# A change to a kernel

A Trainium2 kernel in raw Bass. Each change is traced through the code before it is run; then its result is given, and at the end why.

## The inputs

From the reference program:

~~~python
kernel_name = 'mk_xattn_seq_d2_seqx_r4_93c8c7'
~~~

The reference program's inputs, by name, type and shape:

~~~text
x: float32 [4, 512, 320]
ctx_768: float32 [4, 1601, 192]
L0_xattn_n1_g: float32 [320]
L0_xattn_n1_b: float32 [320]
L0_xattn_q1: float32 [320, 320]
L0_xattn_k1: float32 [320, 320]
L0_xattn_v1: float32 [320, 320]
L0_xattn_o1_w: float32 [320, 320]
L0_xattn_o1_b: float32 [320]
L0_xattn_n2_g: float32 [320]
L0_xattn_n2_b: float32 [320]
L0_xattn_q2: float32 [320, 320]
L0_xattn_k2: float32 [192, 320]
L0_xattn_v2: float32 [192, 320]
L0_xattn_o2_w: float32 [320, 320]
L0_xattn_o2_b: float32 [320]
L0_xattn_n3_g: float32 [320]
L0_xattn_n3_b: float32 [320]
L0_xattn_ff_w1: float32 [320, 2560]
L0_xattn_ff_b1: float32 [2560]
L0_xattn_ff_w2: float32 [1280, 320]
L0_xattn_ff_b2: float32 [320]
L1_xattn_n1_g: float32 [320]
L1_xattn_n1_b: float32 [320]
L1_xattn_q1: float32 [320, 320]
L1_xattn_k1: float32 [320, 320]
L1_xattn_v1: float32 [320, 320]
L1_xattn_o1_w: float32 [320, 320]
L1_xattn_o1_b: float32 [320]
L1_xattn_n2_g: float32 [320]
L1_xattn_n2_b: float32 [320]
L1_xattn_q2: float32 [320, 320]
L1_xattn_k2: float32 [192, 320]
L1_xattn_v2: float32 [192, 320]
L1_xattn_o2_w: float32 [320, 320]
L1_xattn_o2_b: float32 [320]
L1_xattn_n3_g: float32 [320]
L1_xattn_n3_b: float32 [320]
L1_xattn_ff_w1: float32 [320, 2560]
L1_xattn_ff_b1: float32 [2560]
L1_xattn_ff_w2: float32 [1280, 320]
L1_xattn_ff_b2: float32 [320]
~~~

## The kernel

This version passes the check below.

~~~python
from contextlib import ExitStack
import concourse.bass as bass
from concourse import mybir
F32 = mybir.dt.float32
F32R = mybir.dt.float32r
ALU = mybir.AluOpType
ACT = mybir.ActivationFunctionType
AX_X = mybir.AxisListType.X
P = 128
B, T, D = 4, 512, 320
L = 2
J, C = 1601, 192
H, DH = 20, 16
F = 4 * D
EPS = 1e-5
HG = 4
G = H // HG
TT = T // P
KC = 3
DC = [(c * P, min(P, D - c * P)) for c in range(KC)]
CC = C // 2
JP = J + 1
JT = (J + P - 1) // P
FM = F // P
N = L * B
STACK = {"q": (0, 1, 0), "k": (0, 0, 1)}
STACK_ROW = (0, DH, 3 * DH)
MAX_ROW = 2 * DH
ROWS = 4 * DH
SPLIT_RING = 3
VROW = H * (DH + 1)
CHUNKS = [(0, 402), (402, 400), (802, 400), (1202, 400)]
TC_CHUNKS = [(k, min(k + 4, JT)) for k in range(0, JT, 4)]
KEY_ROWS = {"S": [P] * TT, "C": [min(P, J - k * P) for k in range(JT)]}
UNITS = {"S": [(p, q, 0, 0, T) for p in range(HG // 2) for q in range(TT)],
         "C": [(p, q, c, n, cols) for p in range(HG // 2) for q in range(TT) for c, (n, cols) in enumerate(CHUNKS)]}
STAGE = {"n1": (0, 2), "n2": (0, 2), "n3": (0, 2), "gelu": (0, 1),
         "t1": (KC, 1), "t2": (KC, 1), "t3": (KC, 1), "q1": (KC, 3), "k1": (KC, 3), "q2": (KC, 3), "v1": (TT, 2),
         "o1": (TT, 3), "o2": (TT, 3), "tc": (2 * len(TC_CHUNKS), 1), "k2": (KC * len(CHUNKS), 2), "v2": (JT, 1),
         "g": (FM, 3), "a": (FM, 3), "ff2": (TT, 5)}
LN_STAGES = ("n1", "n2", "n3")
def quanta(stage):
    fills, each = STAGE[stage]
    return max(fills, 1) * each
def stages_beside(kind, i):
    if kind == "S":
        if i == 0:
            return [], [], [("n1", 1), ("t1", 1), ("q1", 1), ("k1", 1), ("tc", 0), ("k2", 0)]
        if i == 1:
            return [("v1", 1)], [("o1", 0), ("n2", 0), ("t2", 0), ("q2", 0), ("v2", 0)], []
        return [("v2", i - 1)], [(s, i - 2) for s in ("o2", "n3", "t3", "g", "gelu")], []
    if i == N - 1:
        return [("v2", i)], [(s, i - 1) for s in ("o2", "n3", "t3", "g", "gelu", "a", "ff2")], []
    now = [("a", i - 1), ("ff2", i - 1)] if i else []
    then = [("n1", i + 2)] if i + 2 < N else []
    then += [("o1", i + 1), ("tc", i + 1)]
    then += [("t1", i + 2)] if i + 2 < N else []
    then += [("n2", i + 1)]
    then += [(s, i + 2) for s in ("q1", "k1", "v1")] if i + 2 < N else []
    then += [(s, i + 1) for s in ("t2", "q2", "k2")]
    return ([], [], now + then) if i else ([], then, [])
PHASES = [("S", 0), ("S", 1)]
for _i in range(N - 2):
    PHASES += [("C", _i), ("S", _i + 2)]
PHASES += [("C", N - 2), ("C", N - 1)]
BEFORE = [(s, 0) for s in ("n1", "t1", "q1", "k1", "v1")]
BEHIND = [(s, N - 1) for s in ("o2", "n3", "t3", "g", "gelu", "a", "ff2")]
ORDER = BEFORE + [s for kind, i in PHASES for part in stages_beside(kind, i) for s in part] + BEHIND
assert len(set(ORDER)) == len(ORDER) and len(ORDER) == N * len(STAGE)
FILL0, LN0, SPLIT0 = {}, {}, {}
_fills = _splits = 0
for _s, _i in ORDER:
    FILL0[_s, _i] = _fills
    _fills += STAGE[_s][0]
    if _s in ("n1", "n2", "n3"):
        LN0[_s, _i] = len(LN0)
    if _s in ("q1", "k1", "q2", "k2"):
        SPLIT0[_s, _i] = _splits
        _splits += STAGE[_s][0]
def filled(stage, i):
    return FILL0[stage, i] + STAGE[stage][0]
USES = {"a": {"q1": "qkv1", "k1": "qkv1", "v1": "qkv1", "ff2": "ff_w2"}, "o": {"o1": 0, "o2": 1}, "q2": {"q2": 0},
        "kv2": {"k2": 0, "v2": 0}, "b1": {"n1": 0, "n3": 2}, "b2": {"n2": 1}}
LOAD_BEHIND, LOADED = {}, {}
for _w, _of in USES.items():
    _held = _user = None
    _count = 0
    for _s, _i in ORDER:
        if _s in _of:
            if (_of[_s], _i // B) != _held:
                _held, _count = (_of[_s], _i // B), _count + 1
                LOAD_BEHIND.setdefault(_user, []).append((_w, _of[_s], _i // B))
            LOADED[_w, _s, _i] = 16 * _count
            _user = (_s, _i)
class Group:
    def __init__(self, n, kind, i, g, step0, unit0):
        self.n, self.kind, self.i, self.g, self.par = n, kind, i, g, n % 2
        self.rows, self.units = KEY_ROWS[kind], UNITS[kind]
        self.kt, self.keys = len(self.rows), T if kind == "S" else JP
        self.step0, self.unit0 = step0, unit0
        self.end = step0 + self.kt
GROUPS = []
for _kind, _i in PHASES:
    for _g in range(G):
        _q = GROUPS[-1] if GROUPS else None
        GROUPS.append(Group(len(GROUPS), _kind, _i, _g, _q.end if _q else 0, _q.unit0 + len(_q.units) if _q else 0))
STEP = [(q, k) for q in GROUPS for k in range(q.kt)]
LAST_OF = {(q.kind, q.i): q for q in GROUPS}
def shares(total, parts):
    return [total * (k + 1) // parts - total * k // parts for k in range(parts)]
BEATS, QUANTA, UNITS_AT, TURN_AT = {}, {}, {}, {}
for _kind, _i in PHASES:
    _own = [q for q in GROUPS if (q.kind, q.i) == (_kind, _i)]
    _second, _behind, _any = (sum(quanta(s) for s, _ in part) for part in stages_beside(_kind, _i))
    _rest = _behind or _any
    _weights = [1] * G
    if _kind == "S":
        _weights = [2, 2, 2, 2, 6] if _i != 1 else [3, 3, 3, 1, 3]
    elif _i == N - 2:
        _weights = [1, 1, 1, 1, 0]
    _sum = 0
    for _q, _w in zip(_own, _weights):
        _next = GROUPS[_q.n + 1] if _q.n + 1 < len(GROUPS) else None
        _per = 8 if _kind == "S" and _next and _next.kind == "C" else 4
        _n = BEATS[_q.n] = _per * _q.kt
        _part = _rest * (_sum + _w) // sum(_weights) - _rest * _sum // sum(_weights)
        _sum += _w
        if _q.g == 0 and _behind:
            QUANTA[_q.n] = [0] * _per + shares(_second, _per) + [0] * _per + shares(_part, _n - 3 * _per)
        else:
            QUANTA[_q.n] = shares(_part, _n)
        if _next:
            _from, _to = (7, _n - 5) if _kind == "C" else (4, _n - 3)
            UNITS_AT[_q.n] = [0] * _from + shares(len(_next.units), _to - _from) + [0] * (_n - _to)
            TURN_AT[_q.n] = _n - 2
        else:
            UNITS_AT[_q.n], TURN_AT[_q.n] = [0] * _n, None
def blocks_kernel(nc, x, ctx_in, w, out):
    es = ExitStack()
    with es:
        def sb(name, shape, dt=F32):
            return es.enter_context(nc.sbuf_tensor(name, shape, dt))
        def sem(name):
            return es.enter_context(nc.semaphore(name))
        w_a = sb("w_a", [P, FM * D])
        w3 = w_a[:, 0:3 * KC * D].rearrange("p (i c n) -> p i c n", i=3, c=KC)
        wff2 = w_a[:, :].rearrange("p (m n) -> p m n", m=FM)
        wo = sb("wo", [P, G, D])
        w_q2 = sb("w_q2", [P, KC, D])
        w_kv2 = sb("w_kv2", [CC, 2, 2, D])
        brow = sb("brow", [P, 2, D])
        gcol = sb("gcol", [P, L, 3, 2, KC])
        b1col = sb("b1col", [P, L, 2, FM])
        wsq = {"q1": w3[:, 0], "k1": w3[:, 1], "v1": w3[:, 2], "q2": w_q2}
        X = sb("X", [P, B, TT, D])
        hT = sb("hT", [P, KC, T])
        stats = sb("stats", [P, TT, 6])
        mv = sb("mv", [P, 2, TT, 2])
        rstd = sb("rstd", [P, 2, 2, TT])
        cT_all = sb("cT", [P, 2, JP])
        cT, MXT = cT_all[0:CC], cT_all[CC:CC + 2 * HG, 0, 0:T]
        OA = {"S": sb("OA1", [P, G, T]), "C": sb("OA2", [P, G, T])}
        V = {"S": sb("V1", [P, TT * VROW + DH]), "C": sb("V2", [P, JT * VROW + DH])}
        KS = sb("KS", [P, 2, 2, JP], F32R)
        QS = sb("QS", [P, 2, 2, T], F32R)
        ET = sb("ET", [P, 2, HG, T])
        OU = sb("OU", [P, T])
        SH = sb("SH", [P, T])
        SUMS = sb("SUMS", [2 * 32, 2, 32])
        mx = sb("mx", [P, TT, HG, len(CHUNKS)])
        nm = sb("nm", [P, TT, HG])
        MS = sb("MS", [P, TT, 16], F32R)
        MS8 = MS[:, :, 0:2 * HG].rearrange("p t (h s) -> p t h s", s=2)
        uT = sb("uT", [P, FM * T])
        CT = uT[:, 0:JT * C].rearrange("p (k c) -> p k c", k=JT)
        WH = uT[:, 8 * T:10 * T].rearrange("p (a n) -> p a n", a=2)
        HN = uT[:, 5 * T:5 * T + TT * D].rearrange("p (t n) -> p t n", t=TT)
        wff1 = sb("wff1", [P, 2, KC, P])
        WS = sb("WS", [P, 2, 2, KC, P], F32R)
        HS = sb("HS", [P, 2, KC, T], F32R)
        HS_flat = HS[:, :, :, :].rearrange("p s c n -> p (s c) n")
        ident = sb("ident", [P, P])
        identr = sb("identr", [P, P], F32R)
        minus_half = sb("minus_half", [P, TT])
        pd = [es.enter_context(nc.psum_tensor(f"pd{i}", [P, 2, 512], F32)) for i in range(2)]
        pr = [es.enter_context(nc.psum_tensor(f"pr{i}", [P, 512], F32)) for i in range(2)]
        po = es.enter_context(nc.psum_tensor("po", [P, 512], F32))
        pf = es.enter_context(nc.psum_tensor("pf", [P, 512], F32))
        scr = {(k, i): nc.dram_tensor(f"scr_{k}_{i}", (H, ROWS, JP if k == "k2" else T), F32, kind="Internal").ap()
               for k in ("q1", "k1", "q2", "k2") for i in range(2)}
        inverses = nc.dram_tensor("inverses", (HG, T), F32, kind="Internal").ap()
        def high_tile(j, rows, cols):
            return HS_flat[0:rows, 2 * (j % SPLIT_RING), 0:cols]
        def low_tile(j, rows, cols):
            return HS_flat[0:rows, 2 * (j % SPLIT_RING) + 1, 0:cols]
        def whole_tile(j, rows, cols):
            return WH[0:rows, j % 2, 0:cols]
        def values(q, k, m, h):
            at = k * VROW + (q.g * HG + h) * (DH + 1)
            return V[q.kind][0:m, at:at + 32]
        zeroed = sem("zeroed")
        consts = sem("consts")
        identr_set = sem("identr_set")
        scratch_set = [sem(f"scratch_set{i}") for i in range(2)]
        x_in = sem("x_in")
        small_in = sem("small_in")
        w_in = {k: sem("w_in_" + k) for k in USES}
        ctx_in_sem = sem("ctx_loaded")
        wff1_in = [sem(f"wff1_in{i}") for i in range(2)]
        w_high = sem("w_high")
        w_low = sem("w_low")
        h_high = sem("h_high")
        h_low = sem("h_low")
        fill_ready = sem("fill_ready")
        fill_free = sem("fill_free")
        low_done = sem("low_done")
        stored = [sem(f"stored{i}") for i in range(SPLIT_RING)]
        stats_done = sem("stats_done")
        mean_done = sem("mean_done")
        var_done = sem("var_done")
        rstd_done = sem("rstd_done")
        norm_done = sem("norm_done")
        bias_done = sem("bias_done")
        gelu_done = sem("gelu_done")
        staged = [sem(f"staged{i}") for i in range(2)]
        unit_ready = sem("unit_ready")
        unit_free = sem("unit_free")
        max_steps = sem("max_steps")
        turned = sem("turned")
        max_copied = sem("max_copied")
        max_placed = sem("max_placed")
        score_ready = sem("score_ready")
        score_free = sem("score_free")
        weighed = sem("weighed")
        sums_out = sem("sums_out")
        sums_placed = sem("sums_placed")
        inverted = sem("inverted")
        inverse_stored = sem("inverse_stored")
        inverse_spread = sem("inverse_spread")
        divided = sem("divided")
        x_stored = sem("x_stored")
        block = es.enter_context(nc.Block())
        ZEROED = 3
        CONSTS = 6
        KEY_JOBS = [(c, n, cols) for n, cols in CHUNKS for c in range(KC)]
        ROW_JOBS = [(c, 0, T) for c in range(KC)]
        def jobs(stage):
            return KEY_JOBS if stage == "k2" else ROW_JOBS
        def chunk_no(stage, i, m):
            return i * 2 * FM + (0 if stage == "g" else FM) + m
        def chunk_fill(cc):
            i, c = divmod(cc, 2 * FM)
            return FILL0["g" if c < FM else "a", i] + c % FM
        def turn_of(q, beat):
            return GROUPS[q.n + 1] if beat == TURN_AT[q.n] else None
        def first_unit(q, beat):
            return sum(UNITS_AT[q.n][:beat])
        def behind(q, k, r, per, step, place):
            return GROUPS[q.n - 1] if q.n and k == step and r == {"middle": per // 2, "end": per - 1}[place] else None
        def weighed_at(q, k):
            s = q.step0 + k - 1
            return (s, *STEP[s]) if s >= 0 else None
        @block.sync
        def _(sp):
            def load_weights(which, what, l):
                if which == "a" and what == "qkv1":
                    sp.dma_start(w3, w["qkv1"][l]).then_inc(w_in["a"], 16)
                elif which == "a":
                    sp.dma_start(wff2, w["ff_w2"][l]).then_inc(w_in["a"], 16)
                elif which == "o":
                    sp.dma_start(wo[:, :, :], w["o"][l][:, what]).then_inc(w_in["o"], 16)
                elif which == "q2":
                    sp.dma_start(w_q2[:, :, :], w["q2"][l]).then_inc(w_in["q2"], 16)
                elif which == "kv2":
                    sp.dma_start(w_kv2[:, :, :, :], w["kv2"][l]).then_inc(w_in["kv2"], 16)
                else:
                    sp.dma_start(brow[:, what % 2, :], w["biases"][l:l + 1, what * D:(what + 1) * D].partition_broadcast(P)
                                 ).then_inc(w_in[which], 16)
            def load_context(i):
                full = (JT - 1) * P
                sp.dma_start(CT[:, 0:JT - 1, :], ctx_in[i % B, 0:full, :].rearrange("(t p) c -> p t c", p=P)
                             ).then_inc(ctx_in_sem, 16)
                sp.dma_start(CT[0:J - full, JT - 1, :], ctx_in[i % B, full:J, :]).then_inc(ctx_in_sem, 16)
            def load_chunk(cc):
                i, c = divmod(cc, 2 * FM)
                side, m = (1, c) if c < FM else (0, c - FM)
                if cc >= 2:
                    sp.wait_ge(w_low, cc - 1)
                sp.dma_start(wff1[:, cc % 2, :, :],
                             w["ff_w1"][i // B, m].rearrange("p (c v n) -> p c v n", c=KC, v=2)[:, :, side, :]
                             ).then_inc(wff1_in[cc % 2], 16)
            def store_split(stage, i, f):
                j, (c, n0, cols) = SPLIT0[stage, i] + f, jobs(stage)[f]
                r, m = DC[c]
                sp.wait_ge(low_done, j + 1)
                for s, part in enumerate(STACK[stage[0]]):
                    tile = (low_tile if part else high_tile)(j, m, cols).bitcast(F32)
                    sp.dma_start(scr[stage, i % 2][r // DH:(r + m) // DH, STACK_ROW[s]:STACK_ROW[s] + DH, n0:n0 + cols],
                                 tile).then_inc(stored[j % SPLIT_RING], 16)
            def beside():
                for stage, i in ORDER:
                    fills, each = STAGE[stage]
                    if stage == "n3":
                        for cc in (chunk_no("g", i, 0), chunk_no("g", i, 1)):
                            load_chunk(cc)
                    for f in range(max(fills, 1)):
                        for y in range(each):
                            if y == each - 1 and stage in ("q1", "k1", "q2", "k2"):
                                store_split(stage, i, f)
                            if y == each - 1 and stage in ("g", "a") and chunk_no(stage, i, f) + 2 < (i + 1) * 2 * FM:
                                load_chunk(chunk_no(stage, i, f) + 2)
                            yield
                    for which, what, l in LOAD_BEHIND.get((stage, i), []):
                        if which[0] == "b":
                            sp.wait_ge(bias_done, TT * (LN0[stage, i] + 1))
                        else:
                            sp.wait_ge(fill_ready, filled(stage, i))
                        load_weights(which, what, l)
                    if stage == "tc" and i == 0:
                        sp.wait_ge(fill_ready, filled(stage, i))
                        load_context(1)
                    if stage == "ff2" and i + 2 < N:
                        sp.wait_ge(fill_ready, filled(stage, i))
                        load_context(i + 2)
                    if stage == "ff2" and i // B == L - 1:
                        sp.wait_ge(fill_free, filled(stage, i))
                        sp.dma_start(out[i % B].rearrange("(t p) d -> p t d", p=P), X[:, i % B, :, :]
                                     ).then_inc(x_stored, 16)
            def stage_group(q):
                if q.n >= 2:
                    sp.wait_ge(score_ready, HG * GROUPS[q.n - 2].end)
                if q.g == 0:
                    kinds = ("q1", "k1") if q.kind == "S" else ("q2", "k2")
                    through = max(SPLIT0[k, q.i] + STAGE[k][0] for k in kinds)
                    for s in range(SPLIT_RING):
                        sp.wait_ge(stored[s], 48 * ((through - s + SPLIT_RING - 1) // SPLIT_RING))
                qs, ks = (scr[k + ("1" if q.kind == "S" else "2"), q.i % 2] for k in "qk")
                heads = slice(q.g * HG, q.g * HG + HG)
                sp.dma_start(KS[:, q.par, :, 0:q.keys].bitcast(F32), ks[heads].rearrange("(b e) r n -> (e r) b n", e=2)
                             ).then_inc(staged[q.par], 16)
                sp.dma_start(QS[:, q.par, :, :].bitcast(F32), qs[heads].rearrange("(b e) r n -> (e r) b n", e=2)
                             ).then_inc(staged[q.par], 16)
            def place_maxima(q):
                sp.wait_ge(max_copied, q.n + 1)
                for h in range(HG):
                    row = 64 * (h % 2) + MAX_ROW
                    sp.dma_start(QS[row:row + 2, q.par, h // 2, :].bitcast(F32), MXT[2 * h:2 * h + 2, :]
                                 ).then_inc(max_placed, 16)
            def place_sums(q):
                sp.wait_ge(sums_out, q.n + 1)
                for h in range(HG):
                    row = 32 * h + DH
                    sp.dma_start(SUMS[DH * h:DH * h + DH, 0, :], OU[row:row + 1, :].rearrange("o (a n) -> o a n", a=DH)
                                 ).then_inc(sums_placed, 16)
            def store_inverses(q):
                sp.wait_ge(inverted, q.n + 1)
                sp.dma_start(inverses.rearrange("h (a n) -> (h a) n", n=32), SUMS[:, 1, :]).then_inc(inverse_stored, 16)
            def spread_inverses(q):
                sp.wait_ge(inverse_stored, 16 * (q.n + 1))
                for h in range(HG):
                    sp.dma_start(SH[32 * h:32 * h + DH, :], inverses[h:h + 1, :].partition_broadcast(DH)
                                 ).then_inc(inverse_spread, 16)
            for b in range(B):
                sp.dma_start(X[:, b, :, :], x[b].rearrange("(t p) d -> p t d", p=P)).then_inc(x_in, 16)
                if b == 0:
                    for which, what, l in LOAD_BEHIND[None]:
                        if which in ("a", "b1"):
                            load_weights(which, what, l)
                    for l in range(L):
                        sp.dma_start(gcol[:, l, :, :, :], w["gains"][l]).then_inc(small_in, 16)
                        sp.dma_start(b1col[:, l, :, :], w["ff_b1"][l]).then_inc(small_in, 16)
            sp.wait_ge(consts, CONSTS)
            sp.wait_ge(zeroed, ZEROED)
            for p in range(2):
                for k in ("q", "k"):
                    for which in ("1", "2"):
                        to = scr[k + which, p]
                        n = to.shape[2]
                        ones = ET[0:2, :, :, :].rearrange("p (o a) h n -> p o (a h n)", o=1)
                        zeros = ET[32:32 + DH, :, :, :].rearrange("p (o a) h n -> p o (a h n)", o=1)
                        for r, src, rows in ((MAX_ROW, zeros, DH),) if k == "q" else (
                                (MAX_ROW, ones, 2), (MAX_ROW + 2, zeros, DH - 2)):
                            sp.dma_start(to[:, r:r + rows, :].rearrange("h r n -> r h n"),
                                         src[0:rows, :, 0:n].to_broadcast([rows, H, n])).then_inc(scratch_set[p], 16)
            for which, what, l in LOAD_BEHIND[None]:
                if which not in ("a", "b1"):
                    load_weights(which, what, l)
            load_context(0)
            fill = beside()
            for s in BEFORE:
                for _ in range(quanta(s[0])):
                    next(fill)
            for p in range(2):
                sp.wait_ge(scratch_set[p], 16 * 6)
            stage_group(GROUPS[0])
            place_maxima(GROUPS[0])
            for q in GROUPS:
                if q.n + 1 < len(GROUPS):
                    stage_group(GROUPS[q.n + 1])
                for beat in range(BEATS[q.n]):
                    per = BEATS[q.n] // q.kt
                    k, r = divmod(beat, per)
                    for _ in range(QUANTA[q.n][beat]):
                        next(fill)
                    if behind(q, k, r, per, 0, "end"):
                        place_sums(GROUPS[q.n - 1])
                    if behind(q, k, r, per, 1, "end"):
                        store_inverses(GROUPS[q.n - 1])
                    if behind(q, k, r, per, 2, "middle"):
                        spread_inverses(GROUPS[q.n - 1])
                    if turn_of(q, beat):
                        place_maxima(turn_of(q, beat))
            place_sums(GROUPS[-1])
            store_inverses(GROUPS[-1])
            spread_inverses(GROUPS[-1])
            for _ in fill:
                pass
            sp.wait_ge(x_stored, 16 * B)
            for which, own in w_in.items():
                sp.wait_ge(own, max(n for (k, _, _), n in LOADED.items() if k == which))
            sp.wait_ge(small_in, 16 * 2 * L)
            sp.wait_ge(x_in, 16 * B)
        @block.gpsimd
        def _(pool):
            gp = nc.gpsimd
            gp.memset(ET[:, :, :, :], 0.0).then_inc(zeroed, 1)
            gp.memset(hT[:, :, :], 0.0).then_inc(zeroed, 1)
            gp.memset(MS[:, :, :].bitcast(F32), 0.0).then_inc(zeroed, 1)
            pool.wait_ge(zeroed, ZEROED)
            gp.memset(ET[0:2, :, :, :], 1.0).then_inc(consts, 1)
            gp.memset(minus_half[:, :], -0.5).then_inc(consts, 1)
            gp.memset(SH[:, :], 1.0).then_inc(consts, 1)
            gp.memset(ident[:, :], 0.0).then_inc(identr_set, 1)
            pool.wait_ge(identr_set, 1)
            gp.affine_select(out=ident[:, :], in_=ident[:, :], compare_op=ALU.not_equal, fill=1.0,
                             base=0, pattern=[[-1, P]], channel_multiplier=1).then_inc(consts, 1)
            gp.memset(V["S"][:, :], 1.0).then_inc(consts, 1)
            gp.memset(V["C"][:, :], 1.0).then_inc(consts, 1)
            def split_chunk(cc):
                pool.wait_ge(w_high, cc + 1)
                gp.tensor_tensor(WS[:, cc % 2, 1], wff1[:, cc % 2], WS[:, cc % 2, 0].bitcast(F32), ALU.subtract
                                 ).then_inc(w_low, 1)
            def normalise(stage, i):
                no, s, b = LN0[stage, i], int(stage[1]) - 1, i % B
                pool.wait_ge(mean_done, TT * (no + 1))
                gp.tensor_scalar(rstd[:, no % 2, 0, :], mv[:, no % 2, :, 1], EPS, None, ALU.add).then_inc(var_done, 1)
                pool.wait_ge(var_done, no + 1)
                gp.tensor_tensor(rstd[:, no % 2, 1, :], rstd[:, no % 2, 0, :], minus_half[:, :], ALU.pow
                                 ).then_inc(rstd_done, 1)
                pool.wait_ge(rstd_done, no + 1)
                if FILL0[stage, i]:
                    pool.wait_ge(fill_ready, FILL0[stage, i])
                for t in range(TT):
                    gp.tensor_scalar(HN[:, t, :], X[:, b, t, :], mv[:, no % 2, t, 0:1], rstd[:, no % 2, 1, t:t + 1],
                                     ALU.subtract, ALU.mult).then_inc(norm_done, 1)
                buffer = "b2" if stage == "n2" else "b1"
                pool.wait_ge(w_in[buffer], LOADED[buffer, stage, i])
                for t in range(TT):
                    pool.wait_ge(norm_done, TT * no + t + 1)
                    gp.tensor_tensor(X[:, b, t, :], X[:, b, t, :], brow[:, s % 2, :], ALU.add).then_inc(bias_done, 1)
            def beside():
                for stage, i in ORDER:
                    fills, each = STAGE[stage]
                    if stage in LN_STAGES:
                        normalise(stage, i)
                    if stage == "n3":
                        for m in range(2):
                            split_chunk(chunk_no("g", i, m))
                    for f in range(max(fills, 1)):
                        for y in range(each):
                            if y == each - 1 and stage in ("q1", "k1", "q2", "k2"):
                                j, (c, _, cols) = SPLIT0[stage, i] + f, jobs(stage)[f]
                                m = DC[c][1]
                                pool.wait_ge(fill_free, FILL0[stage, i] + f + 1)
                                gp.tensor_tensor(low_tile(j, m, cols), whole_tile(j, m, cols),
                                                 high_tile(j, m, cols).bitcast(F32), ALU.subtract).then_inc(low_done, 1)
                            if y == each - 1 and stage == "t3":
                                pool.wait_ge(h_high, KC * i + f + 1)
                                gp.tensor_tensor(HS[:, 1, f, :], hT[:, f, :], HS[:, 0, f, :].bitcast(F32), ALU.subtract
                                                 ).then_inc(h_low, 1)
                            if y == each - 1 and stage in ("g", "a") and chunk_no(stage, i, f) + 2 < (i + 1) * 2 * FM:
                                split_chunk(chunk_no(stage, i, f) + 2)
                            yield
            def divide(q):
                pool.wait_ge(inverse_spread, 16 * HG * (q.n + 1))
                if q.i:
                    pool.wait_ge(fill_ready, filled("o1" if q.kind == "S" else "o2", q.i - 1))
                gp.tensor_tensor(OA[q.kind][:, q.g, :], OU[:, :], SH[:, :], ALU.mult).then_inc(divided, 1)
            fill = beside()
            for s in BEFORE:
                for _ in range(quanta(s[0])):
                    next(fill)
            for q in GROUPS:
                for beat in range(BEATS[q.n]):
                    per = BEATS[q.n] // q.kt
                    k, r = divmod(beat, per)
                    for _ in range(QUANTA[q.n][beat]):
                        next(fill)
                    if behind(q, k, r, per, 2, "end"):
                        divide(GROUPS[q.n - 1])
            divide(GROUPS[-1])
            for _ in fill:
                pass
        @block.scalar
        def _(act):
            copy, activation = nc.scalar.copy, nc.scalar.activation
            act.wait_ge(small_in, 16 * 2 * L)
            def split_chunk(cc):
                act.wait_ge(wff1_in[cc % 2], 16 * (cc // 2 + 1))
                if cc >= 2:
                    act.wait_ge(fill_ready, chunk_fill(cc - 2) + 1)
                copy(WS[:, cc % 2, 0], wff1[:, cc % 2]).then_inc(w_high, 1)
            def take(stage, i, f):
                no, l = FILL0[stage, i] + f, i // B
                if stage in ("o1", "o2", "a", "ff2"):
                    if stage == "a" and chunk_no(stage, i, f) + 2 < (i + 1) * 2 * FM:
                        split_chunk(chunk_no(stage, i, f) + 2)
                    return
                act.wait_ge(fill_ready, no + 1)
                if stage in ("t1", "t2", "t3"):
                    s, m = int(stage[1]) - 1, DC[f][1]
                    activation(hT[0:m, f, :], pf[0:m, :], ACT.Identity, scale=gcol[0:m, l, s, 0, f:f + 1],
                               bias=gcol[0:m, l, s, 1, f:f + 1]).then_inc(fill_free, 1)
                    if stage == "t3":
                        if f == 0:
                            through = max(SPLIT0[k] + STAGE[k[0]][0] for k in SPLIT0 if FILL0[k] < no)
                            for r in range(SPLIT_RING):
                                act.wait_ge(stored[r], 48 * ((through - r + SPLIT_RING - 1) // SPLIT_RING))
                        act.wait_ge(fill_free, no + 1)
                        copy(HS[:, 0, f, :], hT[:, f, :]).then_inc(h_high, 1)
                elif stage in ("q1", "k1", "q2", "k2"):
                    j, (c, _, cols) = SPLIT0[stage, i] + f, jobs(stage)[f]
                    m, scale = DC[c][1], DH ** -0.5 if stage[0] == "q" else 1.0
                    if j >= SPLIT_RING:
                        act.wait_ge(stored[j % SPLIT_RING], 48 * (j // SPLIT_RING))
                    activation(high_tile(j, m, cols), pf[0:m, 0:cols], ACT.Copy, scale=scale)
                    if j >= 2:
                        act.wait_ge(low_done, j - 1)
                    activation(whole_tile(j, m, cols), pf[0:m, 0:cols], ACT.Copy, scale=scale).then_inc(fill_free, 1)
                elif stage in ("v1", "v2"):
                    kind = "S" if stage == "v1" else "C"
                    if f == 0 and i:
                        act.wait_ge(weighed, LAST_OF[kind, i - 1].end)
                    m = KEY_ROWS[kind][f]
                    copy(V[kind][0:m, f * VROW:(f + 1) * VROW].rearrange("p (h d) -> p h d", d=DH + 1)[:, :, 0:DH],
                         pf[0:m, 0:D].rearrange("p (h d) -> p h d", d=DH)).then_inc(fill_free, 1)
                elif stage == "tc":
                    c, (k0, k1) = f // len(TC_CHUNKS), TC_CHUNKS[f % len(TC_CHUNKS)]
                    n0, cols = k0 * P, min(J, k1 * P) - k0 * P
                    if k1 == JT:
                        copy(cT[:, c, J:JP], pf[0:CC, cols - 1:cols])
                    copy(cT[:, c, n0:n0 + cols], pf[0:CC, 0:cols]).then_inc(fill_free, 1)
                elif stage == "g":
                    activation(uT[:, f * T:(f + 1) * T], pf[:, :], ACT.Identity, bias=b1col[:, l, 1, f:f + 1]
                               ).then_inc(fill_free, 1)
                    split_chunk(chunk_no(stage, i, f) + 2)
            def beside():
                for stage, i in ORDER:
                    fills, each = STAGE[stage]
                    if stage == "n3":
                        for m in range(2):
                            split_chunk(chunk_no("g", i, m))
                    if stage == "gelu":
                        act.wait_ge(fill_free, filled("g", i))
                        for m in range(FM):
                            activation(uT[:, m * T:(m + 1) * T], uT[:, m * T:(m + 1) * T], ACT.Gelu).then_inc(gelu_done, 1)
                    for f in range(max(fills, 1)):
                        for y in range(each):
                            if fills and y == each - 1:
                                take(stage, i, f)
                            yield
            def exponentials(q, k, pair):
                s = q.step0 + k
                if pair == 0 and s >= 2:
                    act.wait_ge(weighed, s - 1)
                for h in (2 * pair, 2 * pair + 1):
                    act.wait_ge(score_ready, HG * s + h + 1)
                    activation(ET[0:q.rows[k], s % 2, h, :], pr[h % 2][0:q.rows[k], :], ACT.Exp).then_inc(score_free, 1)
            def take_sums(q):
                act.wait_ge(weighed, q.end)
                if q.n:
                    act.wait_ge(divided, q.n)
                copy(OU[:, :], po[:, :]).then_inc(sums_out, 1)
            def take_maxima(q):
                act.wait_ge(turned, q.n + 1)
                if q.n:
                    act.wait_ge(max_placed, 16 * HG * q.n)
                copy(MXT, pd[0][0:2 * HG, 0, :]).then_inc(max_copied, 1)
            fill = beside()
            for s in BEFORE:
                for _ in range(quanta(s[0])):
                    next(fill)
            take_maxima(GROUPS[0])
            for p in range(2):
                act.wait_ge(scratch_set[p], 16 * 6)
            for q in GROUPS:
                for beat in range(BEATS[q.n]):
                    per = BEATS[q.n] // q.kt
                    k, r = divmod(beat, per)
                    for _ in range(QUANTA[q.n][beat]):
                        next(fill)
                    if r == 0:
                        exponentials(q, k, 0)
                    if r == per // 2:
                        exponentials(q, k, 1)
                    if behind(q, k, r, per, 0, "end"):
                        take_sums(GROUPS[q.n - 1])
                    if turn_of(q, beat):
                        take_maxima(turn_of(q, beat))
            take_sums(GROUPS[-1])
            for _ in fill:
                pass
        @block.vector
        def _(dve):
            v = nc.vector
            dve.wait_ge(consts, CONSTS)
            v.tensor_copy(identr[:, :], ident[:, :]).then_inc(identr_set, 1)
            def measure(stage, i):
                no, b = LN0[stage, i], i % B
                if stage == "n1":
                    if i < B:
                        dve.wait_ge(x_in, 16 * B)
                    else:
                        dve.wait_ge(fill_free, filled("ff2", i - B))
                else:
                    dve.wait_ge(fill_free, filled("o1" if stage == "n2" else "o2", i))
                for t in range(TT):
                    v.bn_stats(stats[:, t, :], X[:, b, t, :]).then_inc(stats_done, 1)
                if no >= 2:
                    dve.wait_ge(norm_done, TT * (no - 1))
                for t in range(TT):
                    dve.wait_ge(stats_done, TT * no + t + 1)
                    v.bn_aggr(mv[:, no % 2, t, :], stats[:, t, :]).then_inc(mean_done, 1)
            def take(stage, i, f):
                no, l, b = FILL0[stage, i] + f, i // B, i % B
                if stage in ("o1", "o2", "ff2"):
                    s = {"o1": "n1", "o2": "n2", "ff2": "n3"}[stage]
                    dve.wait_ge(bias_done, TT * LN0[s, i] + f + 1)
                    dve.wait_ge(fill_ready, no + 1)
                    v.tensor_tensor(X[:, b, f, :], pf[:, 0:D], X[:, b, f, :], ALU.add).then_inc(fill_free, 1)
                elif stage == "a":
                    dve.wait_ge(gelu_done, FM * i + f + 1)
                    dve.wait_ge(fill_ready, no + 1)
                    gate = uT[:, f * T:(f + 1) * T]
                    v.scalar_tensor_tensor(gate, pf[:, :], b1col[:, l, 0, f:f + 1], gate, ALU.add, ALU.mult
                                           ).then_inc(fill_free, 1)
            def beside():
                for stage, i in ORDER:
                    fills, each = STAGE[stage]
                    if stage in LN_STAGES:
                        measure(stage, i)
                    for f in range(max(fills, 1)):
                        for y in range(each):
                            if fills and y == each - 1:
                                take(stage, i, f)
                            yield
            def reduce(q, u):
                p, t, c, _, cols = q.units[u]
                no = q.unit0 + u
                dve.wait_ge(unit_ready, no + 1)
                v.reduce_max(mx[:, t, 2 * p:2 * p + 2, c], pd[no % 2][:, :, 0:cols], AX_X).then_inc(unit_free, 1)
                if u == len(q.units) - 1:
                    minus_maxima(q)
            def invert(q):
                dve.wait_ge(sums_placed, 16 * HG * (q.n + 1))
                v.reciprocal(SUMS[:, 1, :], SUMS[:, 0, :]).then_inc(inverted, 1)
            def minus_maxima(q):
                dve.wait_ge(unit_free, q.unit0 + len(q.units))
                v.tensor_reduce(nm[:, :, :], mx[:, :, :, 0:1 if q.kind == "S" else len(CHUNKS)], AX_X, ALU.max, negate=True
                                ).then_inc(max_steps, 1)
                if q.n:
                    dve.wait_ge(turned, q.n)
                dve.wait_ge(max_steps, 3 * q.n + 1)
                v.tensor_copy(MS8[:, :, :, 0], nm[:, :, :]).then_inc(max_steps, 1)
                dve.wait_ge(max_steps, 3 * q.n + 2)
                v.tensor_tensor(MS8[:, :, :, 1], nm[:, :, :], MS8[:, :, :, 0].bitcast(F32), ALU.subtract
                                ).then_inc(max_steps, 1)
            fill = beside()
            for s in BEFORE:
                for _ in range(quanta(s[0])):
                    next(fill)
            for u in range(len(GROUPS[0].units)):
                reduce(GROUPS[0], u)
            for q in GROUPS:
                for beat in range(BEATS[q.n]):
                    for _ in range(QUANTA[q.n][beat]):
                        next(fill)
                    for u in range(UNITS_AT[q.n][beat]):
                        reduce(GROUPS[q.n + 1], first_unit(q, beat) + u)
                    per = BEATS[q.n] // q.kt
                    k, r = divmod(beat, per)
                    if behind(q, k, r, per, 1, "middle"):
                        invert(GROUPS[q.n - 1])
            invert(GROUPS[-1])
            for _ in fill:
                pass
        @block.tensor
        def _(pe):
            mm = nc.tensor.matmul
            pe.wait_ge(zeroed, ZEROED)
            pe.wait_ge(consts, CONSTS)
            pe.wait_ge(identr_set, 2)
            def bank(no):
                if no:
                    pe.wait_ge(fill_free, no)
            def turn_norm(stage, i):
                for c, (r, m) in enumerate(DC):
                    bank(FILL0[stage, i] + c)
                    for t in range(TT):
                        if c == 0:
                            pe.wait_ge(norm_done, TT * LN0["n" + stage[1], i] + t + 1)
                        ins = nc.tensor.transpose(pf[0:m, t * P:(t + 1) * P], HN[:, t, r:r + m], ident[:, :])
                    ins.then_inc(fill_ready, 1)
                    yield
            def project(stage, i):
                buffer = "q2" if stage == "q2" else "a"
                pe.wait_ge(w_in[buffer], LOADED[buffer, stage, i])
                for c, (r, m) in enumerate(DC):
                    bank(FILL0[stage, i] + c)
                    for k in range(KC):
                        ins = mm(pf[0:m, :], wsq[stage][:, k, r:r + m], hT[:, k, :], start=k == 0, stop=k == KC - 1)
                        if k == KC - 1:
                            ins.then_inc(fill_ready, 1)
                        yield
            def self_values(i):
                pe.wait_ge(w_in["a"], LOADED["a", "v1", i])
                for t in range(TT):
                    bank(FILL0["v1", i] + t)
                    for k in range(KC):
                        ins = mm(pf[:, 0:D], hT[:, k, t * P:(t + 1) * P], w3[:, 2, k, :], start=k == 0, stop=k == KC - 1)
                        if k == 1:
                            yield
                    ins.then_inc(fill_ready, 1)
                    yield
            def turn_context(i):
                pe.wait_ge(ctx_in_sem, 32 * (i + 1))
                for f in range(2 * len(TC_CHUNKS)):
                    c, (k0, k1) = f // len(TC_CHUNKS), TC_CHUNKS[f % len(TC_CHUNKS)]
                    bank(FILL0["tc", i] + f)
                    for k in range(k0, k1):
                        m = KEY_ROWS["C"][k]
                        ins = nc.tensor.transpose(pf[0:CC, (k - k0) * P:(k - k0) * P + m],
                                                  CT[0:m, k, c * CC:(c + 1) * CC], ident[0:m, 0:m])
                    ins.then_inc(fill_ready, 1)
                    yield
            def cross_keys(i):
                pe.wait_ge(w_in["kv2"], LOADED["kv2", "k2", i])
                for f, (c, n0, cols) in enumerate(KEY_JOBS):
                    r, m = DC[c]
                    bank(FILL0["k2", i] + f)
                    for k in range(2):
                        ins = mm(pf[0:m, 0:cols], w_kv2[:, 0, k, r:r + m], cT[:, k, n0:n0 + cols], start=k == 0, stop=k == 1)
                        if k == 1:
                            ins.then_inc(fill_ready, 1)
                        yield
            def cross_values(i):
                pe.wait_ge(w_in["kv2"], LOADED["kv2", "v2", i])
                for j, m in enumerate(KEY_ROWS["C"]):
                    bank(FILL0["v2", i] + j)
                    for k in range(2):
                        ins = mm(pf[0:m, 0:D], cT[:, k, j * P:j * P + m], w_kv2[:, 1, k, :], start=k == 0, stop=k == 1)
                    ins.then_inc(fill_ready, 1)
                    yield
            def project_out(stage, i):
                kind = "S" if stage == "o1" else "C"
                pe.wait_ge(w_in["o"], LOADED["o", stage, i])
                pe.wait_ge(divided, LAST_OF[kind, i].n + 1)
                for t in range(TT):
                    bank(FILL0[stage, i] + t)
                    for g in range(G):
                        ins = mm(pf[:, 0:D], OA[kind][:, g, t * P:(t + 1) * P], wo[:, g, :], start=g == 0, stop=g == G - 1)
                        if g in (1, 3):
                            yield
                    ins.then_inc(fill_ready, 1)
                    yield
            def feed_forward(stage, i):
                pe.wait_ge(h_low, KC * (i + 1))
                for m in range(FM):
                    cc = chunk_no(stage, i, m)
                    pe.wait_ge(w_low, cc + 1)
                    bank(FILL0[stage, i] + m)
                    for k in range(KC):
                        for of_w, of_h in ((0, 0), (1, 0), (0, 1)):
                            ins = mm(pf[:, :], WS[:, cc % 2, of_w, k, :], HS[:, of_h, k, :], start=(k, of_w, of_h) == (0, 0, 0),
                                     stop=(k, of_h) == (KC - 1, 1))
                        if k == KC - 1:
                            ins.then_inc(fill_ready, 1)
                        yield
            def feed_back(i):
                pe.wait_ge(w_in["a"], LOADED["a", "ff2", i])
                for t in range(TT):
                    bank(FILL0["ff2", i] + t)
                    for m in range(FM):
                        ins = mm(pf[:, 0:D], uT[:, m * T + t * P:m * T + (t + 1) * P], wff2[:, m, :],
                                 start=m == 0, stop=m == FM - 1)
                        if m == FM - 1:
                            ins.then_inc(fill_ready, 1)
                        if m % 2:
                            yield
            def beside():
                for stage, i in ORDER:
                    if stage in ("t1", "t2", "t3"):
                        yield from turn_norm(stage, i)
                    elif stage in ("q1", "k1", "q2"):
                        yield from project(stage, i)
                    elif stage == "v1":
                        yield from self_values(i)
                    elif stage == "tc":
                        yield from turn_context(i)
                    elif stage == "k2":
                        yield from cross_keys(i)
                    elif stage == "v2":
                        yield from cross_values(i)
                    elif stage in ("o1", "o2"):
                        yield from project_out(stage, i)
                    elif stage in ("g", "a"):
                        yield from feed_forward(stage, i)
                    elif stage == "ff2":
                        yield from feed_back(i)
                    else:
                        for _ in range(quanta(stage)):
                            yield
            def unit(q, u):
                p, t, _, n0, cols = q.units[u]
                no = q.unit0 + u
                if u == 0:
                    pe.wait_ge(staged[q.par], 32 * (q.n // 2 + 1))
                if u == 0 and q.n:
                    pe.wait_ge(max_copied, q.n)
                if no >= 2:
                    pe.wait_ge(unit_free, no - 1)
                for e in range(2):
                    rows = slice(64 * e, 64 * e + ROWS)
                    ins = mm(pd[no % 2][:, e, 0:cols], QS[rows, q.par, p, t * P:(t + 1) * P],
                             KS[rows, q.par, p, n0:n0 + cols], start=True, stop=True)
                ins.then_inc(unit_ready, 1)
            def turn_maxima(q):
                pe.wait_ge(max_steps, 3 * (q.n + 1))
                for t in range(TT):
                    ins = mm(pd[0][0:16, 0, t * P:(t + 1) * P], MS[:, t, :], identr[:, :], start=True, stop=True)
                ins.then_inc(turned, 1)
            def scores(q, k, pair):
                s, m = q.step0 + k, q.rows[k]
                if k == 0 and pair == 0:
                    pe.wait_ge(max_placed, 16 * HG * (q.n + 1))
                for h in (2 * pair, 2 * pair + 1):
                    rows = slice(64 * (h % 2), 64 * (h % 2) + ROWS)
                    no = HG * s + h
                    if no >= 2:
                        pe.wait_ge(score_free, no - 1)
                    mm(pr[h % 2][0:m, :], KS[rows, q.par, pair, k * P:k * P + m], QS[rows, q.par, pair, :],
                       start=True, stop=True).then_inc(score_ready, 1)
            def weigh(s, q, k):
                m = q.rows[k]
                if k == 0:
                    if q.n:
                        pe.wait_ge(sums_out, q.n)
                    if q.g == 0:
                        pe.wait_ge(fill_free, filled("v1" if q.kind == "S" else "v2", q.i))
                pe.wait_ge(score_free, HG * (s + 1))
                for h in range(HG):
                    ins = mm(po[32 * h:32 * h + 32, :], values(q, k, m, h), ET[0:m, s % 2, h, :],
                             start=k == 0, stop=k == q.kt - 1)
                ins.then_inc(weighed, 1)
            fill = beside()
            for s in BEFORE:
                for _ in range(quanta(s[0])):
                    next(fill)
            for u in range(len(GROUPS[0].units)):
                unit(GROUPS[0], u)
            turn_maxima(GROUPS[0])
            for q in GROUPS:
                for beat in range(BEATS[q.n]):
                    per = BEATS[q.n] // q.kt
                    k, r = divmod(beat, per)
                    for _ in range(QUANTA[q.n][beat]):
                        next(fill)
                    for u in range(UNITS_AT[q.n][beat]):
                        unit(GROUPS[q.n + 1], first_unit(q, beat) + u)
                    if r == 0:
                        scores(q, k, 0)
                    if r == per // 2:
                        scores(q, k, 1)
                    if r == per - 1 and weighed_at(q, k):
                        weigh(*weighed_at(q, k))
                    if turn_of(q, beat):
                        turn_maxima(turn_of(q, beat))
            weigh(len(STEP) - 1, *STEP[-1])
            for _ in fill:
                pass
def kernel(**inputs):
    import numpy as np
    import concourse.bacc as bacc
    from concourse.bass_utils import run_bass_kernel_spmd as run
    def both(name):
        return np.stack([np.asarray(inputs[f"L{i}_xattn_{name}"]) for i in range(L)])
    def on_partitions(a):
        padded = np.zeros((L, KC * P, a.shape[2]), a.dtype)
        padded[:, :D] = a
        return padded.reshape(L, KC, P, -1).transpose(0, 2, 1, 3)
    def rows_of_heads(a):
        padded = np.zeros((L, G, HG, 32, D), a.dtype)
        padded[:, :, :, :DH] = a.reshape(L, G, HG, DH, D)
        return padded.reshape(L, G, P, D).transpose(0, 2, 1, 3)
    gains = np.stack([both(f"n{i + 1}_{k}") for i in range(3) for k in "gb"], axis=2)
    arrays = {
        "gains": on_partitions(gains).transpose(0, 1, 3, 2).reshape(L, P, 3, 2, KC),
        "qkv1": np.stack([on_partitions(both(k)) for k in ("q1", "k1", "v1")], axis=2),
        "q2": on_partitions(both("q2")),
        "biases": np.concatenate([both(k) for k in ("o1_b", "o2_b", "ff_b2")], axis=1),
        "o": np.stack([rows_of_heads(both(k + "_w")) for k in ("o1", "o2")], axis=2),
        "kv2": np.stack([both(k).reshape(L, 2, CC, D).transpose(0, 2, 1, 3) for k in ("k2", "v2")], axis=2),
        "ff_w1": on_partitions(both("ff_w1")).reshape(L, P, KC, 2, FM, P).transpose(0, 4, 1, 2, 3, 5).reshape(
            L, FM, P, KC * 2 * P),
        "ff_b1": both("ff_b1").reshape(L, 2, FM, P).transpose(0, 3, 1, 2),
        "ff_w2": both("ff_w2").reshape(L, FM, P, D).transpose(0, 2, 1, 3),
    }
    names = list(arrays)
    arrays.update(x=inputs["x"], ctx=inputs["ctx_768"])
    arrays = {f"{name}_dram": np.ascontiguousarray(a) for name, a in arrays.items()}
    nc = bacc.Bacc("TRN2", target_bir_lowering=False, num_devices=1)
    aps = {name: nc.dram_tensor(name, a.shape, mybir.dt.from_np(a.dtype), kind="ExternalInput").ap()
           for name, a in arrays.items()}
    out = nc.dram_tensor("out_dram", (B, T, D), F32, kind="ExternalOutput").ap()
    blocks_kernel(nc, aps["x_dram"], aps["ctx_dram"], {name: aps[f"{name}_dram"] for name in names}, out)
    return run(nc, [arrays], core_ids=[0]).results[0]["out_dram"]
~~~

## The check

Each version is built for the chip and then run in the instruction-level simulator with its race detector on. The run must end, and the outputs must be finite and agree with the reference within bounds. A version can fail by a data race, a semaphore race, a deadlock, NaN or inf, wrong values, a read of memory that it has not written, or a refusal by the build. The simulator fills memory that was never written with NaN and refuses most reads of bytes that still belong to an earlier tile. The race detector takes semaphore waits and drains, with what follows from them, as order. Queue order serves between TensorE's matmuls and transposes, except in the row-tile case below; on another engine it does not order a compute instruction's write after an earlier compute instruction's read, whatever the distance. It also counts as data races, when nothing orders them, two engines on one PSUM bank and 32-partition quadrant, reads included; two matmuls from different row tiles of one tiling mode into one bank and quadrant; and two Pool instructions in which different Q7 cores both read or both write the same 16 partitions, the cores being counted from each operand's start partition. A wait on an engine's compute instruction covers its earlier compute instructions. Most reads of SBUF or PSUM bytes last written under another tensor's name are refused, padding included.

## Change 1, to the kernel above

~~~diff
--- before.py
+++ after.py
@@ -881,7 +881,7 @@
                         scores(q, k, 0)
                     if r == per // 2:
                         scores(q, k, 1)
-                    if r == per - 1 and weighed_at(q, k):
+                    if r == per // 2 and weighed_at(q, k):
                         weigh(*weighed_at(q, k))
                     if turn_of(q, beat):
                         turn_maxima(turn_of(q, beat))
~~~

### Trace

1. The diff has one hunk, in the TensorE beat loop. `weigh(*weighed_at(q, k))` moves from the beat with `r == per - 1` to the beat with `r == per // 2`, directly behind `scores(q, k, 1)`. It touches the `po` writes, the reads of `ET[.., s % 2, ..]` and `V`, the waits on `sums_out`, `fill_free` and `score_free`, and the `weighed` increment. No shape, slot or count changes.

2. Does the move alter which step is weighed? `weighed_at` still gives s = q.step0 + k - 1, once per k, because `per // 2` occurs once per step. For per = 4 the beat is r = 2 instead of 3; for per = 8 it is 4 instead of 7. The final `weigh(len(STEP) - 1, ...)` is untouched, so `weighed` still counts every step in order.

3. Are the `ET` reads still ordered? `pe.wait_ge(score_free, HG * (s + 1))` requires all four exponentials of step s. At step 1, weigh(0) needs 4. `scores` for step 1, head 3 (no = 7) has already waited for 6. The exponentials of step 2 wait for `weighed` >= 1, so slot 0 is rewritten only after that weigh. Order here comes from semaphores, which did not move.

4. Is `po` still safe across a group change? The last step of the previous group is weighed at k = 0, r = 2. ACT's `take_sums` waits `weighed >= q.end` at r = 3, then increments `sums_out`. The next weigh with k == 0 waits `sums_out >= q.n` at k = 1, and `copy(OU[:, :], po[:, :])` is ordered before it. `po` is a bank of its own, apart from `pr`, `pd` and `pf`. Nothing opens there.

5. The remaining wait is `pe.wait_ge(fill_free, filled("v1" if q.kind == "S" else "v2", q.i))`, taken when the weighed k is 0 and q.g == 0. Has TensorE issued every one of those fills by the new beat? For S0, `v1` of i = 0 lies in `BEFORE`: fills t1 3, q1 3, k1 3, v1 4, so the wait is for 13 and all 13 precede the loop. Its first weigh passes.

6. For S1, `stages_beside` returns `[("v1", 1)]` as the second part, with a non-empty behind part. So group 5 (g = 0) takes the branch `[0] * _per + shares(_second, _per) + [0] * _per + ...`. The next group is also kind S, so per = 4. `quanta("v1")` = 4 * 2 = 8, and shares(8, 4) = [2, 2, 2, 2], at beats 4, 5, 6 and 7, which are k = 1, r = 0 to 3.

7. The fill numbers follow. S0 carries t1 3, q1 3, k1 3, tc 8 (four chunks, two halves) and k2 12, which is 29. With the 13 before, FILL0["v1", 1] = 42 and `filled` = 46. S0's 55 quanta are all spent within its five groups, so `v1` begins exactly at beat 4 of group 5.

8. TensorE's beats of group 5, k = 1, run so: in `self_values`, two quanta make one fill, with `ins.then_inc(fill_ready, 1)` in the second. Beat 4 issues fill 42, beat 5 fill 43, beat 6 fill 44. That makes 45 fills. Then, still in beat 6 (r = 2 = per // 2), `scores` is issued and `weigh(20, group 5, 0)` waits for `fill_free` >= 46.

9. Can anything else raise `fill_free` to 46? Fill 45 belongs to v1, and ACT's `take` does `act.wait_ge(fill_ready, no + 1)`, which is 46, before its copy increments `fill_free`. The 46th `fill_ready` comes from TensorE's beat 7, behind the blocked wait on the same instruction stream. VectorE's fills (o1 and later) also come after it. So `fill_free` stops at 45.

10. In the original placement, r = 3 was beat 7, whose last two quanta are issued before the weigh in the loop body. That placement met the wait; the new one does not. The later S phases and C of N - 1 have `v2` as second part and the same shape, but the run does not get that far.

11. Ranking: steps 2 to 4 give no race ahead of the stall, and no new operand or space is involved. The stall in group 5 is certain on every schedule: TensorE waits for a fill that it has itself still to issue, and ACT waits for TensorE. The forecast is a deadlock at step 21, while S0 runs normally.

Verdict before the run: it deadlocks (chance of passing: 2 in 100).

### Result

The version deadlocked.

~~~text
DeadlockException: Deadlock detected!
simulate(): machine quiescent with 15 timeline(s) still parked — deadlock:
  Core 0: ACT waits for PE, PE waits for ACT.
  Core 0: ACT is stuck at I-4632 (TensorCopy, kernel.py:545): fill_ready (Sem120) is 45 and must be >= 46. PE I-18514 (Matmult, kernel.py:730) would add 1, but comes 7 instructions after I-18506, where PE is stuck; 650 more instructions wou
~~~

## Trying a fix

Steps 8 and 9 found it: ACT's `fill_ready` 45 against 46 is the last `v1` fill of S1, and PE I-18514, the missing increment, sits behind I-18506, the blocked wait of `weigh`. The second part must be issued by r = `per // 2`, also for `v2` in C of N - 1.

~~~diff
--- before.py
+++ after.py
@@ -127,5 +127,6 @@
         _sum += _w
         if _q.g == 0 and _behind:
-            QUANTA[_q.n] = [0] * _per + shares(_second, _per) + [0] * _per + shares(_part, _n - 3 * _per)
+            _by = _per // 2 + 1
+            QUANTA[_q.n] = [0] * _per + shares(_second, _by) + [0] * (2 * _per - _by) + shares(_part, _n - 3 * _per)
         else:
             QUANTA[_q.n] = shares(_part, _n)
~~~

With per = 4, `shares(8, 3)` gives 2, 3, 3 and `shares(13, 3)` gives 4, 4, 5, all issued by r = 2, ahead of `weigh` in that beat. ACT takes the last fill in its own beat. The list keeps its length, and `V` is still rewritten only after `weighed`, reached at k = 0. `sums_out` comes at k = 0, r = 3, earlier too. The denser ping-pong on `pf` keeps its semaphores, so a hidden second fault is unlikely. Chance of passing: 94 in 100.

The patched version passed the check.

The pass confirms the stall in group 5 is gone and the rest of the run holds, C of N - 1 included; the patched version was not run on a chip. It cures the fault: the second part's fills are issued ahead of the early `weigh`. It gives up their spread over four beats for three, also in the S phases from i = 2 on, where this wait did not need it. No other place needs mending.

## Why change 1 failed

The code decides the case: a wait must not stand ahead of an instruction on its own queue without which it cannot be met, directly or through another engine.

The passing kernel weighed at `r == per - 1`, behind that beat's quanta in the loop body, so the whole second part had been issued before the wait.

A chip would hang too (not run): the Trainium skill lists an unsatisfiable set of semaphore waits among the causes of hangs.

The trace in hindsight. Steps 7 to 9 hold and decided the case.

Step 10 is thin on "The later S phases": these share the layout only, since their weigh waits for `v1` of their own i, filled in an earlier phase. Phase C of N - 1 did share the hazard: `shares(13, 4)` is [3, 3, 3, 4], so 9 of 13 `v2` quanta would have been issued by beat 6 (that stall was not reached). The patched version issues all 13 ahead of the weigh. Its pass also bears out the race checks of steps 3 and 4, which the failing run left untested from the stall in group 5 on.

To carry over. When a waiting instruction moves earlier in a hand-made beat schedule, recount for each phase type how many of the producing instructions on its own queue are issued by the new beat, above all where fills are spread over that very step.
